# A change to a kernel

A Trainium2 kernel in raw Bass. Each change is traced through the code before it is run; then its result is given, and at the end why.

## The inputs

From the reference program:

~~~python
kernel_name = 'mk_seq_preln_d1_jaxref_r8_e7e0e7'
~~~

The reference program's inputs, by name, type and shape:

~~~text
L0_attn_x: float32 [8, 512, 128]
L0_attn_Wq: float32 [128, 1024]
L0_attn_bq: float32 [1024]
L0_attn_Wkv: float32 [128, 2048]
L0_attn_bkv: float32 [2048]
L0_attn_Wo: float32 [1024, 128]
L0_attn_bo: float32 [128]
L0_ffn_w1s: float32 [128, 512]
L0_ffn_w2s: float32 [128, 512]
L0_ffn_w3s: float32 [512, 128]
L0_ffn_W1: float32 [8, 128, 512]
L0_ffn_W2: float32 [8, 128, 512]
L0_ffn_W3: float32 [8, 512, 128]
L0_ffn_Wg: float32 [128, 8]
~~~

## The kernel

This version passes the check below. Parts that the changes do not touch are left out, as marked.

~~~python
from contextlib import ExitStack
import concourse.bass as bass
from concourse import mybir
F32 = mybir.dt.float32
F32R = mybir.dt.float32r
BF16 = mybir.dt.bfloat16
F16 = mybir.dt.float16
U32 = mybir.dt.uint32
I32 = mybir.dt.int32
ALU = mybir.AluOpType
ACT = mybir.ActivationFunctionType
AX_X = mybir.AxisListType.X
P = 128
BATCH, SEQ, EMB = 8, 512, 128
HEADS, DHEAD = 16, 64
HALF = DHEAD // 2
GROUP = P // HALF
GROUPS = HEADS // GROUP
QT = SEQ // P
UNITS = [[(0, 0), (1, 0), (1, 1)], [(2, k) for k in range(3)], [(3, k) for k in range(4)]]
NU = len(UNITS)
STEPS = GROUP * NU
BSTEPS = GROUPS * STEPS
GW = GROUP * DHEAD
TILES = BATCH * QT
EPS = 1e-5
EXPERTS, INTER = 8, 512
TOKENS = BATCH * SEQ
ROW = EMB + 1
NOBODY = TOKENS
RTILES = TILES + EXPERTS - 1
SLOTS = RTILES * P
CHUNK = INTER // P
RING = 8
AHEAD = 2
NEG = -1e30
# ... lines 37 to 49 stand in the diff
CHUNKS_PER_BATCH = sum(len(chunks_of(i)) for i in range(GROUPS))
assert CHUNKS_PER_BATCH % 2 == 0
def chunk_at(b, hg, kind, last=False):
    n = chunks_before(hg, kind, last)
    return FIRST_CHUNKS + CHUNKS_PER_BATCH * b + n, (FIRST_CHUNKS + n) % 2
def first_chunk(m):
    return m, m % 2
def end_chunk(i):
    m, bank = chunk_at(BATCH - 1, GROUPS - 1, WO, True)
    return m + 1 + i, (bank + 1 + i) % 2
def attention(nc, ctx, x, wqk, wv, wo, bqk, bv, bo, tables, x_res, xn2, logits, xt2_all, zeros_to, consts):
    def sb(name, shape, dt):
        return ctx.enter_context(nc.sbuf_tensor(name, shape, dt))
# ... lines 63 to 69 stand in the diff
    wv_lo = sb("wv_lo", [P, NG, GW], F16)
    wo_hi = sb("wo_hi", [P, 2 * NG, EMB], F16)
    wo_lo = sb("wo_lo", [P, 2 * NG, EMB], F16)
    wo_raw = xn2[:, :, :].rearrange("p t r -> p (t r)")[:, 0:2 * NG * EMB].rearrange("p (g m) -> p g m", m=EMB)
    rope = sb("rope", [P, 2, 2, 2, SEQ], F32)
    bqk_s = sb("bqk_s", [P, NG, 4], F32)
    bv_s = sb("bv_s", [P, 2 * NG], F32)
    bo_s = sb("bo_s", [P, 1], F32)
    ident = consts["ident"]
    ident_b = sb("ident_b", [P, P], BF16)
    causal = sb("causal", [P, P], BF16)
    zero_row = sb("zero_row", [P, ROW], F32)
    bias_col = sb("bias_col", [P, 1], F32)
    acc = sb("acc", [P, SEQ], F32)
    stats = sb("stats", [P, QT, 6], F32)
    mv = sb("mv", [P, QT, 2], F32)
    veps = sb("veps", [P, QT], F32)
    mhalf = sb("mhalf", [P, QT], F32)
    wait_pad = sb("wait_pad", [P, 1], F32)
    rstd = sb("rstd", [P, QT], F32)
    xn = sb("xn", [P, QT, EMB], F32)
    stats2 = sb("stats2", [P, QT, 6], F32)
    mv2 = sb("mv2", [P, QT, 2], F32)
    veps2 = sb("veps2", [P, QT], F32)
    rstd2 = sb("rstd2", [P, QT], F32)
    xn2_t = sb("xn2_t", [P, QT, EMB], F32)
    xt2 = sb("xt2", [P, SEQ], F32)
    wg_s = sb("wg_s", [P, EXPERTS], F32)
    xt_hi = sb("xt_hi", [P, 2, SEQ], F16)
    xt_lo = sb("xt_lo", [P, 2, SEQ], F16)
    k_half = sb("k_half", [P, 2, SEQ], F32)
# ... lines 101 to 109 stand in the diff
    up = sb("up", [P, 2], I32)
    down = sb("down", [P, 2], I32)
    rope_down = sb("rope_down", [P, 1], F32)
    o_up = sb("o_up", [P, 1], F32)
    o_down = sb("o_down", [P, 1], F32)
    w_up, wo_up = (up[:, i:i + 1].bitcast(F32) for i in range(2))
    w_down, wo_down = (down[:, i:i + 1].bitcast(F32) for i in range(2))
    w_pieces = ((wqk_hi, wqk_lo, 0, 1), (wv_hi, wv_lo, 0, 1), (wqk_hi, wqk_lo, 1, 2), (wqk_hi, wqk_lo, 2, NG), (wv_hi, wv_lo, 1, NG))
    def w_piece(k):
        hi, lo, g0, g1 = w_pieces[k]
        first, wide = (0, 4 * P) if hi is wqk_hi else (NG * 4 * P, GW)
        flat = (lambda t: t[:, g0:g1, :, :].rearrange("p g k m -> p (g k m)")) if hi is wqk_hi else (
            lambda t: t[:, g0:g1, :].rearrange("p g m -> p (g m)"))
        return flat(hi), flat(lo), w_raw[:, first + g0 * wide:first + g1 * wide]
    probs = [sb(f"probs{u}", [P, len(UNITS[u]) * P], F32) for u in range(NU)]
    pt_hi = [sb(f"pt_hi{u}", [P, len(UNITS[u]), P], F16) for u in range(NU)]
    pt_lo = [sb(f"pt_lo{u}", [P, len(UNITS[u]), P], F16) for u in range(NU)]
    negmax = sb("negmax", [P, 2, QT, GROUP], F32)
    rowsum = sb("rowsum", [P, 2, QT, GROUP], F32)
    recip = sb("recip", [P, QT, GROUP], F32)
    o_sb = sb("o_sb", [P, QT, GW], F32)
    ot_hi = sb("ot_hi", [P, 2, QT, P], F16)
    ot_lo = sb("ot_lo", [P, 2, QT, P], F16)
    with ExitStack() as pctx:
        ps_s = pctx.enter_context(nc.psum_tensor("ps_s", [P, 2, 512], F32))
        ps_pt = pctx.enter_context(nc.psum_tensor("ps_pt", [P, 2, 512], F32))
        ps_o = pctx.enter_context(nc.psum_tensor("ps_o", [P, 2, 2, GW], F32))
        ps_m = pctx.enter_context(nc.psum_tensor("ps_m", [P, 2, 512], F32))
        in_qkv = sem("in_qkv")
        in_rope = sem("in_rope")
        in_w = sem("in_w")
        in_next = sem("in_next")
        in_x0 = sem("in_x0")
        in_x = sem("in_x")
# ... lines 144 to 146 left out
        wsplit = sem("wsplit")
# ... lines 148 to 151 left out
        chunk = sem("chunk")
# ... lines 153 to 162 left out
        qmul = sem("qmul")
        qad = sem("qad")
        qam = sem("qam")
        radd = sem("radd")
        rhi = sem("rhi")
        rlo = sem("rlo")
        stacked = [sem(f"stacked{h}") for h in range(GROUP)]
        wsum = sem("wsum")
# ... lines 171 to 190 left out
        otd = sem("otd")
# ... lines 192 to 194 left out
        added = sem("added")
        resd = sem("resd")
        block = pctx.enter_context(nc.Block())
        def tiles_of(u):
            blocks = UNITS[u]
            return [(i, slice(P * min(n for n, b in enumerate(blocks) if b[0] == i),
                              P * (1 + max(n for n, b in enumerate(blocks) if b[0] == i))))
                    for i in sorted({b[0] for b in blocks})]
        def place(j):
            return j % NU, (j % STEPS) // NU, (j // STEPS) % 2
        @block.sync
        def _(sp):
            xr = x.rearrange("b (t p) e -> p (b t) e", p=P)
            sp.dma_start(x_res[:, QT:2 * QT, :], xr[:, 0:QT, :]).then_inc(in_x0, 16)
            sp.dma_start(w_raw[:, 0:4 * NG * P], wqk).then_inc(in_qkv, 16)
            sp.dma_start(w_raw[:, 4 * NG * P:4 * NG * P + NG * GW], wv).then_inc(in_qkv, 16)
            sp.dma_start(ident[:, :], tables["ident"]).then_inc(in_qkv, 16)
            sp.dma_start(bqk_s[:, :, :], bqk).then_inc(in_qkv, 16)
            sp.dma_start(rope[:, :, :, :, :], tables["rope"]).then_inc(in_rope, 16)
            for dst, src in ((wo_raw.rearrange("p g m -> p (g m)"), wo), (bv_s[:, :], bv),
                             (bo_s[:, :], bo.rearrange("(e o) -> e o", o=1)), (ident_b[:, :], tables["ident_b"]),
                             (causal[:, :], tables["causal"]), (wg_s[:, :], tables["wg"])):
                sp.dma_start(dst, src).then_inc(in_w, 16)
            next_consts = [name for name in consts if name != "ident"]
            for name in next_consts:
                sp.dma_start(consts[name][:, :], tables[name]).then_inc(in_next, 16)
            sp.dma_start(x_res[:, 2 * QT:, :], xr[:, QT:, :]).then_inc(in_x, 16)
            def stack_head(G, h):
                used = STEPS * (G - 1) + NU * (h + 1)
                if not isinstance(G, int):
                    used = sp.snap(used)
                if h == 0:
                    sp.wait_ge(rlo, 2 * G + 2)
# ... lines 228 to 234 stand in the diff
                    back = bass.AP(tensor=src.tensor, offset=src.offset + 3 * SEQ,
                                   ap=[list(src.ap[0]), [-SEQ, 3], [1, SEQ]])
                    sp.dma_start(low, back).then_inc(stacked[h], 16)
            def save_xn2(b):
                dst = xn2[:, bass.ds(b * QT, QT), 0:EMB] if isinstance(b, int) else xn2_slot(b)
                x_off = b * (P * SEQ) if isinstance(b, int) else sp.snap(b * (P * SEQ))
                sp.wait_ge(ln2, 13 * b + 13)
                sp.dma_start(dst, xn2_t[:, :, :]).then_inc(xn2_saved, 16)
                x_dst = bass.AP(tensor=xt2_all.tensor, offset=x_off, ap=[[SEQ, P], [1, SEQ]])
                sp.wait_ge(xt2d, b + 1)
                sp.dma_start(x_dst, xt2[:, :]).then_inc(xt2_saved, 16)
            def xn2_slot(b):
                full = xn2[:, 0:QT, 0:EMB]
                return bass.AP(tensor=full.tensor, offset=sp.snap(b * (QT * ROW)), ap=[list(a) for a in full.ap])
            def batch(b, last):
                for hg in range(NG - 1 if last else NG):
                    for h in range(GROUP):
                        stack_head(NG * b + hg + 1, h)
                    if hg == 1:
                        save_xn2(b)
            sp.sem_inc(xn2_saved, 16)
            sp.sem_inc(xt2_saved, 16)
            for h in range(GROUP):
                stack_head(0, h)
            sp.wait_ge(const, 7)
            sp.dma_start(zeros_to, zero_row[:, :].rearrange("p (o r) -> p o r", o=1).broadcast_to([P, SLOTS // P, ROW])).then_inc(filled, 16)
            for b in range(BATCH):
                batch(b, b == BATCH - 1)
            save_xn2(BATCH)
            for sm, v in ((xn2_saved, 16 * (BATCH + 2)), (xt2_saved, 16 * (BATCH + 2)), (filled, 16),
                          (in_next, 16 * len(next_consts))):
                sp.wait_ge(sm, v)
        @block.gpsimd
        def _(pool):
# ... lines 269 to 287 left out
                pool.wait_ge(ln2, 13 * b + 9)
                nc.gpsimd.tensor_tensor(rstd2[:, :], veps2[:, :], mhalf[:, :], ALU.pow).then_inc(ln2_rstd, 1)
            def normalised(out, slot, mv, rstd, ln, ln_rstd, n):
                pool.wait_ge(ln_rstd, n + 1)
                xs = x_res[:, bass.ds(slot * QT, QT), :]
                by_row = lambda a: a.unsqueeze(2).broadcast_to([P, QT, EMB])
                nc.gpsimd.tensor_tensor(out[:, :, :], xs, by_row(mv[:, :, 0]), ALU.subtract).then_inc(ln, 2)
                pool.wait_ge(ln, 13 * n + 11)
                nc.gpsimd.tensor_tensor(out[:, :, :], out[:, :, :], by_row(rstd[:, :]), ALU.mult).then_inc(ln, 2)
            def norm_rows(n):
                rstd_of(n)
                pool.wait_ge(xt_h, n)
                normalised(xn, n + 1, mv, rstd, ln, ln_rstd, n)
            def norm2_rows(b):
                rstd2_of(b)
                pool.wait_ge(xn2_saved, 16 * b + 16)
                pool.wait_ge(xt2_saved, 16 * b + 16)
                normalised(xn2_t, b, mv2, rstd2, ln2, ln2_rstd, b)
            def k_products(G):
                for ab in range(2):
                    pool.wait_ge(kbd, 2 * G + ab + 1)
                    nc.gpsimd.tensor_tensor(prod[:, 0, ab, :, :], k_half[:, ab:ab + 1, :].broadcast_to([P, 2, SEQ]),
                                            rope[:, 0, ab, :, :], ALU.mult).then_inc(kmul, 1)
            def q_first(G):
                pool.wait_ge(qad, G - 1)
                pool.wait_ge(radd, 2 * G)
                nc.gpsimd.tensor_tensor(prod[:, 1, 0, :, :], qa_half[:, :].unsqueeze(1).broadcast_to([P, 2, SEQ]),
                                        rope[:, 1, 0, :, :], ALU.mult).then_inc(qam, 1)
            def rotate(G, kq):
                if kq:
                    pool.wait_ge(qam, G)
                pool.wait_ge(qmul if kq else kmul, G + 3 if kq else 2 * G + 2)
                pool.wait_ge(rlo, 2 * (G - 1) + kq + 1)
                nc.gpsimd.tensor_tensor(rot[:, kq, :, :], prod[:, kq, 0, :, :], prod[:, kq, 1, :, :],
# ... lines 322 to 345 stand in the diff
                    norm2_rows(norm2)
# ... lines 347 to 354 stand in the diff
                        group_work(NG * b + hg + 1, b + 1 if hg == 0 and not last else None,
                                   b if hg == 1 else None, not (last and hg == NG - 2))
            rstd_of(0)
            pool.wait_ge(roped, 2)
# ... lines 359 to 364 stand in the diff
        @block.scalar
        def _(act):
# ... lines 367 to 373 stand in the diff
            def xt_high(b, at):
                m, bank = at
                act.wait_ge(chunk, m + 1)
                nc.scalar.copy(xt_hi[:, b % 2, :], ps_m[:, bank, :]).then_inc(xt_h, 1)
            def xt2_copy(b, at):
                m, bank = at
                act.wait_ge(chunk, m + 1)
                act.wait_ge(xt2_saved, 16 * b + 16)
# ... lines 382 to 388 stand in the diff
                if not first:
                    act.wait_ge(kmul, 2 * (G - 1) + ab + 1)
                nc.scalar.activation(k_half[:, ab, :], ps_m[:, bank, :], ACT.Identity, bias=bqk_s[:, hg, ab:ab + 1]).then_inc(kbd, 1)
            def q_bias(G, hg, at):
                m, bank = at
                act.wait_ge(chunk, m + 1)
                act.wait_ge(qam, G - 1)
                nc.scalar.activation(qa_half[:, :], ps_m[:, bank, :], ACT.Identity, bias=bqk_s[:, hg, QA:QA + 1]).then_inc(qad, 1)
            def v_first(G, c, par, at, first):
                m, bank = at
                act.wait_ge(chunk, m + 1)
                if not first:
                    act.wait_ge(pvd, STEPS * (G - 1) + 3)
                nc.scalar.activation(v_parts[:, par, 0, 2 * c:2 * c + 2, :].rearrange("p t d -> p (t d)"), ps_m[:, bank, :],
                                     ACT.Copy, scale=V_DOWN).then_inc(v1, 1)
            def exp(n, j):
                u, h, par = place(j)
                act.wait_ge(maxed, n + 1)
                act.wait_ge(turned, n + 1)
                for i, cols in tiles_of(u):
                    last = nc.scalar.activation(probs[u][:, cols], ps_s[:, j % 2, cols], ACT.Exp, bias=negmax[:, par, i, h:h + 1],
                                                accum_out=rowsum[:, par, i, h:h + 1])
                last.then_inc(expd, 1)
            def pt_high(n, j):
                u = j % NU
                act.wait_ge(turned, n + 4)
                act.wait_ge(pvd, n + 1)
                nc.scalar.copy(pt_hi[u][:, :, :].rearrange("p k q -> p (k q)"),
                               ps_pt[:, j % 2, 0:len(UNITS[u]) * P]).then_inc(pthi, 1)
            def ot_copy(c, at):
                m, bank = at
                act.wait_ge(chunk, m + 1)
                nc.scalar.copy(ot_hi[:, :, 2 * c:2 * c + 2, :].rearrange("p f t q -> p f (t q)"),
                               ps_m[:, bank, :].rearrange("p (f q) -> p f q", f=2)).then_inc(otd, 1)
            def batch(b, last):
                for hg in range(NG):
                    tail = last and hg == NG - 1
                    G = NG * b + hg + 1
                    for t in range(STEPS):
                        j = STEPS * hg + t
                        if not (last and j + 2 >= BSTEPS):
                            exp(BSTEPS * b + j + 2, j + 2)
                        if not (last and j + 1 >= BSTEPS):
                            pt_high(BSTEPS * b + j + 1, j + 1)
                        for c in range(2):
                            if t == SLOT_OF[(OT0, OT1)[c]]:
                                ot_copy(c, chunk_at(b, hg, OT0 + c, last))
                        if not tail:
                            for c in range(2):
                                if t == SLOT_OF[(V01, V23)[c]]:
                                    v_first(G, c, (hg + 1) % 2, chunk_at(b, hg, (V01, V23)[c], last), False)
                        if t == SLOT_OF[QA] and not (last and hg >= NG - 2):
                            q_bias(G + 1, (hg + 2) % NG, chunk_at(b, hg, QA))
                        for kind in (KA, KB):
                            if t == SLOT_OF[kind] and not (last and hg >= NG - 2):
# ... lines 444 to 450 stand in the diff
            for k in range(2):
                w_high(k)
            act.wait_ge(in_rope, 16)
            nc.scalar.activation(rope[:, 0, :, :, :], rope[:, 0, :, :, :], ACT.Copy, scale=rope_down[:, :]).then_inc(roped, 1)
            act.wait_ge(scaled, 2)
            for ab in range(2):
                k_bias(0, ab, 0, first_chunk(1 + ab), True)
            w_high(2)
            for c in range(2):
                v_first(0, c, 0, first_chunk(5 + c), True)
            act.wait_ge(in_w, 96)
            nc.scalar.activation(probs[2][:, :].bitcast(BF16).rearrange("p (g m) -> p g m", m=EMB), wo_raw, ACT.Square,
                                 accum_out=w_sum[:, 1:2]).then_inc(wosum, 1)
            high(0, 0)
            for ab in range(2):
                k_bias(1, ab, 1, first_chunk(8 + ab), False)
            high(0, 1)
            for k in range(3, len(w_pieces)):
                w_high(k)
            act.wait_ge(woscaled, 1)
            nc.scalar.activation(wo_hi[:, :, :], wo_raw, ACT.Copy, scale=wo_up).then_inc(woh, 1)
            exp(0, 0)
            exp(1, 1)
            pt_high(0, 0)
            for b in range(BATCH):
                batch(b, b == BATCH - 1)
            for c in range(2):
                ot_copy(c, end_chunk(c))
            xt2_copy(BATCH, end_chunk(4))
        @block.vector
        def _(dve):
            dve.sem_inc(ptlo, 2)
            dve.sem_inc(normed, 1)
            dve.sem_inc(added, 1)
# ... lines 485 to 509 left out
            def xt_low(b, bank):
                dve.wait_ge(xt_h, b + 1)
                nc.vector.tensor_tensor(xt_lo[:, b % 2, :], ps_m[:, bank, :], xt_hi[:, b % 2, :], ALU.subtract).then_inc(xt_l, 1)
            def q_products(G, ab, hg, at, first):
                m, bank = at
                dve.wait_ge(chunk, m + 1)
                if not first:
                    dve.wait_ge(radd, 2 * G)
                nc.vector.scalar_tensor_tensor(
                    out=prod[:, 1, ab, :, :], in0=ps_m[:, bank, :].rearrange("p (o s) -> p o s", o=1).broadcast_to([P, 2, SEQ]),
                    scalar=bqk_s[:, hg, QA + ab:QA + ab + 1], in1=rope[:, 1, ab, :, :],
                    op0=ALU.add, op1=ALU.mult).then_inc(qmul, 1)
            def scales(k, norm, done, ready):
                dve.wait_ge(done, 1)
                n = [expo[:, k, i:i + 1] for i in range(6)]
                steps = ((n[0], norm.bitcast(I32), 23, None, ALU.arith_shift_right, None),
# ... lines 526 to 530 left out
                for i, (out, src, x, y, op, then) in enumerate(steps):
                    if i:
                        dve.wait_ge(ready, min(i, 4))
                    kinds = {} if then is None else {"op1": then}
                    nc.vector.tensor_scalar(out, src, x, y, op, **kinds).then_inc(ready, 1)
# ... lines 536 to 539 left out
            def w_low(k):
                hi, lo, raw = w_piece(k)
                dve.wait_ge(wsplit_hi, k + 1)
                nc.vector.scalar_tensor_tensor(out=lo, in0=raw, scalar=w_up, in1=hi, op0=ALU.mult, op1=ALU.subtract).then_inc(wsplit, 1)
# ... lines 544 to 569 left out
                    ALU.mult).then_inc(normed, 1)
            def ot_low(G, c, at):
                m, bank = at
                dve.wait_ge(otd, 2 * G + c + 1)
                hi = ot_hi[:, :, 2 * c:2 * c + 2, :].rearrange("p f t q -> p f (t q)")
                nc.vector.tensor_tensor(ot_lo[:, :, 2 * c:2 * c + 2, :].rearrange("p f t q -> p f (t q)"),
                                        ps_m[:, bank, :].rearrange("p (f q) -> p f q", f=2), hi, ALU.subtract).then_inc(otl, 1)
            def accumulate(hg, ordinal, at):
                m, bank = at
                dve.wait_ge(chunk, m + 1)
                if hg == 0:
                    nc.vector.tensor_scalar(acc[:, :], ps_m[:, bank, :], bias_col[:, :], None, ALU.add).then_inc(added, 1)
                else:
                    dve.wait_ge(added, ordinal + 1)
                    nc.vector.tensor_tensor(acc[:, :], ps_m[:, bank, :], acc[:, :], ALU.add).then_inc(added, 1)
            def residual(slot, at):
                m, bank = at
                dve.wait_ge(chunk, m + 1)
                xs = x_res[:, bass.ds(slot * QT, QT), :].rearrange("p t e -> p (t e)")
                nc.vector.scalar_tensor_tensor(out=xs, in0=ps_m[:, bank, :], scalar=o_down[:, :], in1=xs, op0=ALU.mult,
                                               op1=ALU.add).then_inc(resd, 1)
            def batch(b, last):
                for hg in range(NG):
                    tail = last and hg == NG - 1
                    g = NG * b + hg
                    for t in range(STEPS):
                        j = STEPS * hg + t
                        if t == STEPS - 1:
                            normalise(g, 0)
                        if not (last and j + 3 >= BSTEPS):
                            rowmax(BSTEPS * b + j + 3, j + 3)
                        if t == 0:
                            normalise(g - 1, 1)
                        if not (last and j + 1 >= BSTEPS):
                            pt_low(BSTEPS * b + j + 1, j + 1)
                        if t == SLOT_OF[QB] and not tail:
                            q_products(g + 1, 1, (hg + 1) % NG, chunk_at(b, hg, QB), False)
                        if not tail:
                            for c in range(2):
                                if t == SLOT_OF[(V01, V23)[c]]:
                                    v_low(g + 1, c, (hg + 1) % 2, chunk_at(b, hg, (V01, V23)[c], last)[1])
                        for c in range(2):
                            if t == SLOT_OF[OT0 + c]:
                                ot_low(g, c, chunk_at(b, hg, OT0 + c, last))
                        if t == SLOT_OF[WO]:
                            accumulate((hg + NG - 1) % NG, g, chunk_at(b, hg, WO, last))
                        if hg == 1 and t == SLOT_OF[BACK]:
                            residual(b, chunk_at(b, hg, BACK))
                        if t == STEPS - 2:
                            reciprocals(g, hg % 2)
                        if hg == 1:
                            if t == 4:
                                dve.wait_ge(resd, b + 1)
                                nc.vector.memset(wait_pad[:, :], 0.0)
                                ln_stats(b, b, stats2, mv2, ln2)
                        if hg == 2 and t == SLOT_OF[LG]:
# ... lines 626 to 632 stand in the diff
            ln_veps(0, mv, veps, ln, X_UP ** -2)
            ln_apply(1, 0, xn, mv, rstd, ln, ln_rstd)
            scales(0, ps_m[:, 1, 0:1], wnorm, scaling)
            nc.vector.tensor_scalar(rope_down[:, :], w_down, 1.0 / X_UP, None, ALU.mult).then_inc(scaled, 1)
            w_low(0)
            xt_low(0, 0)
            bqk_flat = bqk_s[:, :, :].rearrange("p g k -> p (g k)")
            nc.vector.tensor_scalar(bqk_flat, bqk_flat, w_up, X_UP, ALU.mult, ALU.mult).then_inc(scaled, 1)
            w_low(1)
            dve.wait_ge(in_rope, 16)
            dve.wait_ge(scaled, 1)
            rope_q = rope[:, 1, :, :, :].rearrange("p a h s -> p (a h s)")
            nc.vector.tensor_scalar(rope_q, rope_q, rope_down[:, :], None, ALU.mult).then_inc(roped, 1)
            dve.wait_ge(roped, 2)
            for ab in range(2):
                q_products(0, ab, 0, first_chunk(3 + ab), True)
            w_low(2)
            for c in range(2):
                v_low(0, c, 0, first_chunk(5 + c)[1])
            for kq in range(2):
                dve.wait_ge(qmul if kq else kmul, 2)
                nc.vector.tensor_tensor(rot[:, kq, :, :], prod[:, kq, 0, :, :], prod[:, kq, 1, :, :], ALU.add).then_inc(radd, 1)
# ... lines 655 to 661 stand in the diff
                w_low(k)
            scales(1, ps_s[:, 1, 0:1], wonorm, woscaling)
            nc.vector.tensor_scalar(o_up[:, :], w_up, wo_up, X_UP * V_DOWN, ALU.mult, ALU.mult).then_inc(woscaled, 1)
            nc.vector.tensor_scalar(o_down[:, :], w_down, wo_down, 1.0 / (X_UP * V_DOWN), ALU.mult, ALU.mult).then_inc(woscaled, 1)
            dve.wait_ge(woscaled, 2)
            dve.wait_ge(bsum, 1)
            nc.vector.scalar_tensor_tensor(out=bias_col[:, :], in0=ps_s[:, 0, 0:1], scalar=bo_s[:, :], in1=o_up[:, :],
                                           op0=ALU.add, op1=ALU.mult).then_inc(biased, 1)
            dve.wait_ge(woh, 1)
            nc.vector.scalar_tensor_tensor(out=wo_lo[:, :, :], in0=wo_raw, scalar=wo_up, in1=wo_hi[:, :, :],
                                           op0=ALU.mult, op1=ALU.subtract).then_inc(wol, 1)
            for n in range(3):
                rowmax(n, n)
            pt_low(0, 0)
            dve.wait_ge(in_x, 16)
            for b in range(BATCH):
                batch(b, b == BATCH - 1)
            normalise(NG * BATCH - 1, 1)
            for c in range(2):
                ot_low(NG * BATCH, c, end_chunk(c))
            accumulate(NG - 1, NG * BATCH, end_chunk(2))
            residual(BATCH, end_chunk(3))
            dve.wait_ge(resd, BATCH + 1)
            ln_stats(BATCH, BATCH, stats2, mv2, ln2)
            ln_veps(BATCH, mv2, veps2, ln2, 1.0)
            dve.wait_ge(xn2_saved, 16 * BATCH + 16)
            ln_apply(BATCH, BATCH, xn2_t, mv2, rstd2, ln2, ln2_rstd)
            take_logits(BATCH, end_chunk(5))
        @block.tensor
        def _(pe):
            pe.sem_inc(turned, 3)
            pe.sem_inc(pvd, 3)
            def split3(out, a_hi, a_lo, b_hi, b_lo, start=True, stop=True):
                nc.tensor.matmul(out, a_hi, b_hi, start=start, stop=False)
                nc.tensor.matmul(out, a_hi, b_lo, start=False, stop=False)
                return nc.tensor.matmul(out, a_lo, b_hi, start=False, stop=stop)
            def bank_read(kind, g, hg, b, last):
                order = [(i, k) for i in range(NG) for k in chunks_of(i, last)]
                at = order.index((hg, kind))
# ... lines 701 to 706 left out
                if before in (KA, KB):
                    pe.wait_ge(kbd, 2 * (g + 2) + 1 + before - KA)
                elif before == QA:
                    pe.wait_ge(qad, g + 1)
                elif before == QB:
                    pe.wait_ge(qmul, g + 4)
                elif before in (OT0, OT1):
                    pe.wait_ge(otl, 2 * g + 1 + before - OT0)
                elif before in (V01, V23):
                    pe.wait_ge(v2, 2 * (g + 1) + 1 + before - V01)
                elif before == WO:
                    pe.wait_ge(added, g + 2)
                elif before == BACK:
                    pe.wait_ge(resd, b + 1)
                elif before == LNT:
                    pe.wait_ge(xt_l, b + 2)
                elif before == LN2:
                    pe.wait_ge(xt2d, b + 1)
                elif before == LG:
                    pe.wait_ge(lgd, b + 1)
            def project_qk(kind, hg, bank, x):
                split3(ps_m[:, bank, :], wqk_hi[:, hg, kind, :], wqk_lo[:, hg, kind, :], xt_hi[:, x, :], xt_lo[:, x, :]).then_inc(chunk, 1)
            def project_v(c, hg, bank, x):
                for u in range(2):
                    t = 2 * c + u
                    last = split3(ps_m[:, bank, u * GW:(u + 1) * GW], xt_hi[:, x, t * P:(t + 1) * P], xt_lo[:, x, t * P:(t + 1) * P],
                                  wv_hi[:, hg, :], wv_lo[:, hg, :])
                last.then_inc(chunk, 1)
            def project(kind, G, bank):
                hg, x = G % NG, G // NG % 2
                if kind <= QB:
                    project_qk(kind, hg, bank, x)
                else:
                    project_v(0 if kind == V01 else 1, hg, bank, x)
# ... lines 741 to 766 left out
            def scores(n, j, g):
                u, h, _ = place(j)
                if u == 0:
                    pe.wait_ge(stacked[h], 64 * (g + 1))
# ... lines 771 to 788 left out
            def values(n, j, g):
# ... lines 790 to 795 left out
                for blk, (i, k) in enumerate(UNITS[u]):
                    out = ps_o[:, i // 2, i % 2, h * DHEAD:(h + 1) * DHEAD]
                    for pt, parts in ((pt_hi[u], (0, 1)), (pt_lo[u], (0,))):
                        for v in parts:
                            last = nc.tensor.matmul(out, pt[:, blk, :], v_parts[:, par, v, k, h * DHEAD:(h + 1) * DHEAD],
                                                    start=(k == 0 and pt is pt_hi[u] and v == 0),
                                                    stop=(k == i and pt is pt_lo[u]))
                last.then_inc(pvd, 1)
            def issue(kind, g, hg, b, bank):
                if kind in (KA, KB, QA):
                    if hg == 2:
                        pe.wait_ge(xt_l, b + 2)
                    project(kind, g + 2, bank)
                elif kind in (QB, V01, V23):
                    project(kind, g + 1, bank)
                elif kind in (OT0, OT1):
                    turn_o(kind - OT0, 2 * g + kind - OT0 + 1, bank)
                elif kind == BACK:
                    pe.wait_ge(added, g + 1)
                    turn_back(bank)
                elif kind == LNT:
                    turn_x(b + 1, xn, ln, bank)
                elif kind == LN2:
                    turn_x(b, xn2_t, ln2, bank)
                elif kind == LG:
                    router(b, bank)
            def batch(b, last):
                for hg in range(NG):
                    g = NG * b + hg
                    for t in range(STEPS):
# ... lines 826 to 831 left out
                        wo_bank = chunk_at(b, hg, WO, last)[1]
                        if t == SLOT_OF[WO]:
                            out_project((hg + NG - 1) % NG, 1, wo_bank).then_inc(chunk, 1)
                        for kind in chunks_of(hg, last):
                            if t == SLOT_OF[kind] and kind != WO:
                                bank_read(kind, g, hg, b, last)
                                issue(kind, g, hg, b, chunk_at(b, hg, kind, last)[1])
                        if t == SLOT_OF[WO] - 1:
                            bank_read(WO, g, hg, b, last)
# ... lines 841 to 846 left out
            pe.wait_ge(wsum, 1)
            nc.tensor.matmul(ps_m[:, 1, 0:1], ones_f[:, :], w_sum[:, 0:1], start=True, stop=True).then_inc(wnorm, 1)
            pe.wait_ge(wsplit, 1)
            pe.wait_ge(xt_l, 1)
            project(KA, 0, 1)
            for m, (kind, hg, read, value) in enumerate((
                    (KB, 0, xt_l, 1), (QA, 0, kbd, 1), (QB, 0, kbd, 2), (V01, 0, qmul, 1),
                    (V23, 0, qmul, 2), (QA, 1, v2, 1), (KA, 1, v2, 2), (KB, 1, qmul, 3))):
                if kind == V01:
                    pe.wait_ge(wsplit, 2)
                if kind == QA and hg == 1:
                    pe.wait_ge(wsplit, 3)
                pe.wait_ge(read, value)
                project(kind, hg, m % 2)
# ... lines 861 to 865 left out
            nc.tensor.matmul(ps_s[:, 1, 0:1], ones_f[:, :], w_sum[:, 1:2], start=True, stop=True).then_inc(wonorm, 1)
            pe.wait_ge(wsplit, len(w_pieces))
# ... lines 868 to 887 left out
def mixture(nc, ctx, x_res, xn2, logits, xt2_all, routed, base, w_shared, w_experts, consts, out):
    def sb(name, shape, dt):
        return ctx.enter_context(nc.sbuf_tensor(name, shape, dt))
# ... lines 891 to 893 left out
    WALL = 3 * INTER
# ... lines 895 to 897 left out
    w_raw = sb("w_raw", [P, 2, WALL], F32)
# ... lines 899 to 916 left out
    xt_raw = sb("xt_raw", [P, 2, SEQ], F32)
    xt_hi = sb("fxt_hi", [P, 2, SEQ], F32R)
    xt_lo = sb("fxt_lo", [P, 2, SEQ], F32R)
# ... lines 920 to 980 left out
    def _(sp):
        for v in range(2):
# ... lines 983 to 985 left out
            sp.dma_start(w_raw[:, v, :], w_experts[v]).then_inc(in_w[v], 16)
# ... lines 987 to 990 left out
        def pair(k, last):
            for v in range(2):
                b = 2 * k + v
                if not last:
                    e_off = (b + 2) * (P * WALL)
                    x_off = (b + 3) * (P * SEQ)
                    sp.wait_ge(sxl, b + 1)
                    sp.dma_start(xt_raw[:, v, :], bass.AP(tensor=xt2_all.tensor, offset=x_off, ap=[[SEQ, P], [1, SEQ]])
                                 ).then_inc(in_x[v], 16)
                    sp.wait_ge(wlo, b + 1)
                    sp.dma_start(w_raw[:, v, :], bass.AP(tensor=w_experts.tensor, offset=e_off, ap=[[WALL, P], [1, WALL]])
                                 ).then_inc(in_w[v], 16)
            for v in range(2):
                b = 2 * k + v
                dst, src = base[bass.ds(b * SEQ, SEQ), :], x_res[:, bass.ds((b + 1) * QT, QT), :]
# ... lines 1006 to 1009 left out
                sp.dma_start(dst, src).then_inc(based, 16)
# ... lines 1011 to 1027 left out
    def _(pool):
        nc.gpsimd.memset(yt[:, 1, :], 0.0).then_inc(zero, 1)
        pool.wait_ge(slotted, 2)
        for b in range(BATCH):
# ... lines 1032 to 1036 left out
            for first in range(0, WALL, PIECE):
                part = slice(first, first + PIECE)
                ins = nc.gpsimd.tensor_tensor(we_lo[:, b, part], w_raw[:, b % 2, part], we_hi[:, b, part].bitcast(F32), ALU.subtract)
# ... lines 1040 to 1068 left out
    def _(act):
        act.sem_inc(sye, 2)
        act.wait_ge(in_ws, 16)
        nc.scalar.copy(ws_hi[:, :], ws_raw[:, :]).then_inc(wshi, 1)
        def x_high(k, v):
            act.wait_ge(in_x[v], 16 * k + 16)
            nc.scalar.copy(xt_hi[:, v, :], xt_raw[:, v, :]).then_inc(sxh, 1)
# ... lines 1076 to 1079 left out
        def h_high(s, p):
            act.wait_ge(shm, s + 3)
            act.wait_ge(syc, s + 1)
            nc.scalar.copy(ht_hi[:, p, :], hid[:, p, :]).then_inc(shh, 1)
        def w_high(k, v):
            act.wait_ge(in_w[v], 16 * k + 16)
            e = 2 * k + v
            nc.scalar.copy(we_hi[:, bass.ds(e, 1), :].rearrange("p o w -> p (o w)"), w_raw[:, v, :]).then_inc(whi, 1)
        def y_copy(b, v):
            act.wait_ge(syc, CHUNK * b + CHUNK + 2)
            act.wait_ge(syt, b + 1)
            nc.scalar.copy(yt[:, v, :], ps_y[:, v, :]).then_inc(sye, 1)
# ... lines 1092 to 1111 left out
        def row_high(j, v):
            act.wait_ge(rxt, j + 1)
            nc.scalar.copy(rxt_hi[:, v % 2, :], ps_x[:, 0:P]).then_inc(rxh, 1)
# ... lines 1115 to 1118 left out
        def turned_high(j, v):
            act.wait_ge(rht, j + 1)
            nc.scalar.copy(ht_hi[:, v % 2, :], ps_t[:, :]).then_inc(rhh, 1)
# ... lines 1122 to 1138 left out
    def _(dve):
# ... lines 1140 to 1171 left out
        src, d = 0, 1
        while d < T:
            V.tensor_copy(cum[1 - src][:, :, 0:d], cum[src][:, :, 0:d])
            link(V.tensor_tensor(cum[1 - src][:, :, d:], cum[src][:, :, d:], cum[src][:, :, 0:T - d], ALU.add))
            src, d = 1 - src, 2 * d
        link(V.tensor_tensor(excl[:, :, :], counts, cum[src][:, :, :], ALU.subtract))
        link(V.tensor_scalar(count_i[:, :], cum[src][:, :, T - 1], float(P - 1), None, ALU.add))
# ... lines 1179 to 1371 left out
def build(nc, t, out):
    dram = lambda name, shape: nc.dram_tensor(name, shape, F32, kind="Internal").ap()
    routed = dram("routed", [SLOTS, ROW])
    base = dram("base", [TOKENS, EMB])
    xt2_all = dram("xt2_all", [BATCH + 1, P, SEQ])
    with ExitStack() as ctx:
        sb = lambda name, shape, dt: ctx.enter_context(nc.sbuf_tensor(name, shape, dt))
# ... lines 1379 to 1390 left out
def kernel(**inputs):
# ... lines 1392 to 1397 left out
    def halves(w):
        w = w.reshape(w.shape[0], GROUPS, GROUP, 2, HALF)
        return w.transpose(0, 1, 3, 2, 4).reshape(w.shape[0], GROUPS, 2, P)
    wq, wkv = a["L0_attn_Wq"], a["L0_attn_Wkv"]
    wqk = np.concatenate([halves(wkv[:, :H * D]), halves(wq)], axis=2).reshape(P, -1)
    bqk = np.concatenate([halves(a["L0_attn_bkv"][None, :H * D]), halves(a["L0_attn_bq"][None])], axis=2)
    inv = (np.float32(1.0) / np.float32(10000.0) ** (np.arange(0, D, 2, dtype=np.float32) / np.float32(D))).astype(np.float32)
    ang = np.arange(SEQ, dtype=np.float32)[:, None] * inv[None, :]
# ... lines 1406 to 1431 left out
    t = {k: nc.dram_tensor(k + "_dram", v.shape, _mybir.dt.from_np(v.dtype), kind="ExternalInput").ap() for k, v in arrays.items()}
    out = nc.dram_tensor("out_dram", a["L0_attn_x"].shape, F32, kind="ExternalOutput").ap()
# ... lines 1434 to 1436 left out
~~~

## The check

Each version is built for the chip and then run in the instruction-level simulator with its race detector on. The run must end, and the outputs must be finite and agree with the reference within bounds. A version can fail by a data race, a semaphore race, a deadlock, NaN or inf, wrong values, a read of memory that it has not written, or a refusal by the build. The simulator fills memory that was never written with NaN and refuses most reads of bytes that still belong to an earlier tile. The race detector takes semaphore waits and drains, with what follows from them, as order. Queue order serves between TensorE's matmuls and transposes, except in the row-tile case below; on another engine it does not order a compute instruction's write after an earlier compute instruction's read, whatever the distance. It also counts as data races, when nothing orders them, two engines on one PSUM bank and 32-partition quadrant, reads included; two matmuls from different row tiles of one tiling mode into one bank and quadrant; and two Pool instructions in which different Q7 cores both read or both write the same 16 partitions, the cores being counted from each operand's start partition. A wait on an engine's compute instruction covers its earlier compute instructions. Most reads of SBUF or PSUM bytes last written under another tensor's name are refused, padding included.

## Change 1, to the kernel above

~~~diff
--- before.py
+++ after.py
@@ -37,13 +37,13 @@
 X_UP = 2.0 ** 12
 V_DOWN = 2.0 ** -16
 KA, KB, QA, QB, OT0, OT1, V01, V23, WO, BACK, LNT, LN2, LG = range(13)
-SLOT_OF = {QB: 0, OT0: 1, OT1: 2, LNT: 3, BACK: 3, QA: 4, KA: 5, KB: 6, WO: 8, V01: 9, V23: 10, LN2: 11, LG: 11}
+SLOT_OF = {QB: 0, OT0: 1, OT1: 2, BACK: 3, LNT: 7, QA: 4, KA: 5, KB: 6, WO: 8, V01: 9, V23: 10, LN2: 11, LG: 11}
 FIRST_CHUNKS = 10
 def chunks_of(hg, last=False):
     kinds = [OT0, OT1, WO]
     kinds += [] if last and hg == GROUPS - 1 else [QB, V01, V23]
     kinds += [] if last and hg >= GROUPS - 2 else [KA, KB, QA]
-    kinds += {1: [BACK, LN2], 2: [LG] if last else [LG, LNT]}.get(hg, [])
+    kinds += {1: [BACK, LN2] if last else [BACK, LN2, LNT], 2: [LG]}.get(hg, [])
     return sorted(kinds, key=lambda k: (SLOT_OF[k], -k))
 def chunks_before(hg, kind, last=False):
     return sum(len(chunks_of(i, last)) for i in range(hg)) + chunks_of(hg, last).index(kind)
@@ -63,7 +63,6 @@
     def sem(name):
         return ctx.enter_context(nc.semaphore(name))
     NG = GROUPS
-    w_raw = sb("aw_raw", [P, NG * (4 * P + GW)], F32)
     wqk_hi = sb("wqk_hi", [P, NG, 4, P], F16)
     wqk_lo = sb("wqk_lo", [P, NG, 4, P], F16)
     wv_hi = sb("wv_hi", [P, NG, GW], F16)
@@ -101,9 +100,10 @@
     qa_half = sb("qa_half", [P, SEQ], F32)
     prod = sb("prod", [P, 2, 2, 2, SEQ], F32)
     rot = sb("rot", [P, 2, 2, SEQ], F32)
-    halves = sb("halves", [P, 2, 4, SEQ], F32R)
+    halves = [sb(f"halves{i}", [P, 2, 4, SEQ], F32R) for i in range(2)]
     stack = [sb(f"stack{h}", [P, 3, SEQ], F32R) for h in range(GROUP)]
     v_parts = sb("v_parts", [P, 2, 2, QT, GW], F16)
+    w_raw = halves[1][:, :, :, :].rearrange("p a k s -> p (a k s)").bitcast(F32)[:, 0:NG * (4 * P + GW)]
     w_sum = sb("w_sum", [P, 2], F32)
     ones_f = sb("ones_f", [P, P], F32)
     expo = sb("expo", [P, 2, 6], I32)
@@ -228,7 +228,7 @@
                 if not isinstance(G, int) or G > 0:
                     sp.wait_ge(scored, used)
                 for ab in range(2):
-                    src = halves[HALF * h:HALF * (h + 1), ab, :, :].bitcast(F32)
+                    src = halves[G % 2][HALF * h:HALF * (h + 1), ab, :, :].bitcast(F32)
                     dst = stack[h][HALF * ab:HALF * (ab + 1), :, :].bitcast(F32)
                     sp.dma_start(dst, src[:, 0:3, :]).then_inc(stacked[h], 16)
                     low = stack[h][2 * HALF + HALF * ab:2 * HALF + HALF * (ab + 1), :, :].bitcast(F32)
@@ -322,24 +322,26 @@
                                         ALU.add).then_inc(radd, 1)
             def high(G, kq):
                 pool.wait_ge(radd, 2 * G + kq + 1)
-                if kq == 0:
+                if G == 1:
+                    pool.wait_ge(wsplit, len(w_pieces))
+                if G > 1:
                     for h in range(GROUP):
-                        pool.wait_ge(stacked[h], 64 * G)
-                nc.gpsimd.tensor_copy(halves[:, :, kq, :], rot[:, kq, :, :]).then_inc(rhi, 1)
+                        pool.wait_ge(stacked[h], 64 * (G - 1))
+                nc.gpsimd.tensor_copy(halves[G % 2][:, :, kq, :], rot[:, kq, :, :]).then_inc(rhi, 1)
             def k_low(G):
                 pool.wait_ge(rhi, 2 * G + 1)
-                nc.gpsimd.tensor_tensor(halves[:, :, 3, :], rot[:, 0, :, :], halves[:, :, 0, :].bitcast(F32),
+                nc.gpsimd.tensor_tensor(halves[G % 2][:, :, 3, :], rot[:, 0, :, :], halves[G % 2][:, :, 0, :].bitcast(F32),
                                         ALU.subtract).then_inc(rlo, 1)
             def q_low(G):
                 pool.wait_ge(rhi, 2 * G + 2)
-                nc.gpsimd.tensor_tensor(halves[:, :, 2, :], rot[:, 1, :, :], halves[:, :, 1, :].bitcast(F32),
+                nc.gpsimd.tensor_tensor(halves[G % 2][:, :, 2, :], rot[:, 1, :, :], halves[G % 2][:, :, 1, :].bitcast(F32),
                                         ALU.subtract).then_inc(rlo, 1)
             def group_work(G, norm=None, norm2=None, next_k=True):
-                high(G, 0)
-                k_low(G)
                 rotate(G, 1)
                 high(G, 1)
                 q_low(G)
+                if norm is not None:
+                    norm_rows(norm)
                 if next_k:
                     q_first(G + 1)
                 if norm2 is not None:
@@ -347,8 +349,8 @@
                 if next_k:
                     k_products(G + 1)
                     rotate(G + 1, 0)
-                if norm is not None:
-                    norm_rows(norm)
+                    high(G + 1, 0)
+                    k_low(G + 1)
             def batch(b, last):
                 for hg in range(NG):
                     if not (last and hg == NG - 1):
@@ -359,6 +361,8 @@
             k_products(0)
             k_products(1)
             rotate(1, 0)
+            high(1, 0)
+            k_low(1)
             for b in range(BATCH):
                 batch(b, b == BATCH - 1)
             rstd2_of(BATCH)
@@ -367,7 +371,7 @@
             act.sem_inc(expd, 3)
             act.wait_ge(in_qkv, 64)
             squares = rot[:, :, :, :].rearrange("p k h s -> p (k h s)").bitcast(BF16)
-            nc.scalar.activation(squares[:, 0:NG * (4 * P + GW)], w_raw[:, :], ACT.Square, accum_out=w_sum[:, 0:1]).then_inc(wsum, 1)
+            nc.scalar.activation(squares[:, 0:NG * (4 * P + GW)], w_raw, ACT.Square, accum_out=w_sum[:, 0:1]).then_inc(wsum, 1)
             def w_high(k):
                 hi, _, raw = w_piece(k)
                 nc.scalar.activation(hi, raw, ACT.Copy, scale=w_up).then_inc(wsplit_hi, 1)
@@ -382,7 +386,7 @@
                 nc.scalar.copy(xt2[:, :], ps_m[:, bank, :]).then_inc(xt2d, 1)
             def high(G, kq):
                 act.wait_ge(radd, 2 * G + kq + 1)
-                nc.scalar.copy(halves[:, :, kq, :], rot[:, kq, :, :]).then_inc(rhi, 1)
+                nc.scalar.copy(halves[G % 2][:, :, kq, :], rot[:, kq, :, :]).then_inc(rhi, 1)
             def k_bias(G, ab, hg, at, first):
                 m, bank = at
                 act.wait_ge(chunk, m + 1)
@@ -444,7 +448,7 @@
                                 k_bias(G + 1, kind, (hg + 2) % NG, chunk_at(b, hg, kind), False)
                         if hg == 1 and t == SLOT_OF[LN2]:
                             xt2_copy(b, chunk_at(b, hg, LN2))
-                        if hg == 2 and not last and t == SLOT_OF[LNT]:
+                        if hg == 1 and not last and t == SLOT_OF[LNT]:
                             xt_high(b + 1, chunk_at(b, hg, LNT))
             xt_high(0, first_chunk(0))
             act.wait_ge(scaled, 1)
@@ -626,7 +630,7 @@
                             take_logits(b, chunk_at(b, hg, LG, last))
                         if hg == 0 and t == 3 and not last:
                             ln_stats(b + 2, b + 1, stats, mv, ln)
-                        if hg == 2 and not last and t == SLOT_OF[LNT]:
+                        if hg == 1 and not last and t == SLOT_OF[LNT]:
                             xt_low(b + 1, chunk_at(b, hg, LNT)[1])
             dve.wait_ge(in_x0, 16)
             ln_stats(1, 0, stats, mv, ln)
@@ -655,7 +659,7 @@
             q_products(1, 0, 1, first_chunk(7), False)
             for kq in range(2):
                 dve.wait_ge(rhi, kq + 1)
-                nc.vector.tensor_tensor(halves[:, :, 2 if kq else 3, :], rot[:, kq, :, :], halves[:, :, kq, :].bitcast(F32),
+                nc.vector.tensor_tensor(halves[0][:, :, 2 if kq else 3, :], rot[:, kq, :, :], halves[0][:, :, kq, :].bitcast(F32),
                                         ALU.subtract).then_inc(rlo, 1)
             dve.wait_ge(in_w, 96)
             for k in range(3, len(w_pieces)):
~~~

### Trace

1. The diff in order:
   - `SLOT_OF` and `chunks_of`: LNT moves from hg 2, slot 3 to hg 1, slot 7, and is absent from hg 1 when `last`.
   - `aw_raw` is removed.
   - `halves` becomes two F32R tensors, and `w_raw` becomes a view of `halves[1]`.
   - `stack_head` reads `halves[G % 2]`.
   - Pool `high`, `k_low` and `q_low` use the parity, and `high` new waits.
   - `group_work` runs `high` and `k_low` one group early, and `norm_rows` earlier; the Pool prologue gains `high(1, 0)` and `k_low(1)`.
   - ACT `squares` and `high` follow the new names.
   - `xt_high` and `xt_low` move to hg 1.
   - The DVE prologue uses `halves[0]`.

2. Shapes. GROUPS = 4, GW = 256. `w_raw` needs 4 * 768 = 3072 words and `halves[1]` has 2*4*512 = 4096. SBUF grows by 16384 - 12288 = 4096 bytes per partition; the full total cannot be formed from the printed lines. The weights are written and read under the name `halves1`, so no foreign-name read arises.

3. Does `high(1, 0)` overwrite weights still being read? It waits `wsplit` >= 5, the fifth `w_low`. Each `w_low(k)` waits `wsplit_hi` >= k + 1, and ACT's Square precedes every `w_high`. All three kinds of reader are therefore covered. The DVE increments of `rlo` precede `w_low(3)`, so `rlo` reaches 2 before Pool makes it 3. `rhi` reaches 2 before that as well, through the DVE wait on `rhi`.

4. Reuse for G = 2: `stacked[h]` >= 64, group 0's four DMAs of 16, the last readers of `halves[0]`. G = 17 needs 1024, groups 0..15. The last, G = 31, needs 64 * 30, groups 0..29. Each is the full count, so the reads from the buffer of G - 2 have ended.

5. `rot`: `rotate(G + 1, 0)` waits `rlo` >= 2G + 1, which is `k_low(G)`, now issued a group earlier. `rotate(G, 1)` waits for 2G, which is `q_low(G - 1)`. `group_work(31)` has `next_k` false, and `k_low(31)` was done in `group_work(30)`. The sequence is complete.

6. Could the earlier `norm_rows` block Pool? At hg 0 it needs the DVE statistics of t = 3; `q_first` behind it needs QA of t = 4. For b = 0 it waits `xt_h` >= 1, from the prologue. The printed lines show no cycle.

7. `xt_hi` parity: batch b, hg 1, t = 7 overwrites the half last used for groups up to 4b - 1, whose V projections ran in batch b - 1, hg 2. The wait on the LNT chunk covers those PE instructions.

8. Chunk numbers, non-last. hg 0 has 9 chunks. hg 1 has QB, OT0, OT1, BACK, QA, KA, KB, LNT, WO, V01, V23, LN2 = 12. hg 2 has 10 and hg 3 has 9, total 40, even. `chunk_at` and the PE use the same order, and in hg 1 WO's bank wait falls on KB. Batches 0..6 agree.

9. Last batch, b = 7, base 10 + 280 = 290. With `last` true, hg 1 has 11 chunks, without LNT. Before the change hg 1 was the same for both values of `last`; now it is not. Which callers omit `last`? BACK, QA, KA and KB sit before LNT or in hg 0, so their indices agree. Two callers do not.

10. First: `xt2_copy(b, chunk_at(b, hg, LN2))`. The PE issues LN2 with `last`: n = 9 + 10 = 19, m = 309, bank 1. ACT computes n = 9 + 11 = 20, m = 310, bank 0. That is the QB chunk of hg 2, t = 0. ACT copies a q projection into `xt2`, which is a wrong value.

11. Is that copy also a bank conflict? DVE's step 24 runs `pt_low(25)` before `q_products`. The body of `pt_low` is left out; if it waits for ACT's `pt_high(25)`, behind `xt2_copy`, the copy is ordered before what follows on DVE.

12. Second: `q_products(g + 1, 1, (hg + 1) % NG, chunk_at(b, hg, QB), False)` at b = 7, hg 2. The omitted `last` sums 9 + 12 = 21, so m = 311, bank 1, `chunk` >= 312. The PE put QB at m = 310, bank 0. Chunk 311 in bank 1 is OT0, issued at hg 2, t = 1. DVE thus waits for OT0 and reads its bank.

13. ACT's legitimate reader of that bank is `ot_copy(0, chunk_at(b, hg, OT0, last))`: m = 311, bank 1, also `chunk` >= 312. Does anything order it against `q_products`? ACT's step 25 waits `maxed` 28 + earlier batches' counts, from `rowmax(27)`, which precedes `q_products` in DVE order; its other printed waits are on the PE. DVE's `q_products` waits only on `chunk` and on `radd`. Neither waits for the other. Both read all 128 partitions of `ps_m` bank 1. The Trainium skill's PSUM page says that two engines on one bank and quadrant collide, reads against reads included.

14. Can these points be reached, or do the off-by-one waits hang first? ACT at step 23 has already issued `exp` 25 and `pt_high` 24 and then waits for QB of PE step 24. QB's bank wait is for V23, whose readers are done by step 22. The PE lines 826 to 831 are left out; a hang would need step 24 to wait there for `exp` 26 ahead of QB. OT0's bank wait is `xt2d` >= 8, which the wrong copy still increments. OT0 needs the normalised half from the end of hg 1, already made. DVE has done `rowmax(27)` and `pt_low(25)` before it blocks. Nothing printed closes a cycle.

15. Weighing: `xt2` and the last q products take wrong data, which would show in the output. The unordered ACT and DVE reads of bank 1 should be reported during the run, ahead of that comparison. A hang remains possible through the unseen PE lines. The forecast is a data race in the last batch, on `ps_m` bank 1 between `q_products` and `ot_copy`.

Verdict before the run: it fails with a data race (chance of passing: 3 in 100).

### Result

The version failed with a data race.

~~~text
PsumBankConflict: PSUM bank conflict (core 0): DVE READ(ps_m) and the earlier Activation READ(ps_m) both use PSUM bank 7, partitions 0-31, and nothing orders them: the earlier instruction is Activation instruction #1093 and engine DVE is only synchronized with Activation instructions through #1089.
Prior Instruction I-4816 : ACT TensorCopy wait:S[chunk]>=312 out=[dt.float16@ot_hi_set:[[1024, 128], [512, 2], [1, 256]]] in=[dt.float32@ps_m_set+512:[[1024, 128], [1, 512]]]  update:S[otd]++1
Current Instruction I-7479 : DVE TensorScalarPtr wait:S[radd]>=62 out=[dt.float32@prod_set+3072:[[4096, 128], [1, 1024]]] in=[dt.float32@ps_m_set+512:[[1024, 128], [0, 2], [1, 512]], dt.float32@bqk_s_set+15:[[16, 128], [1, 1]], dt.float32@rope_set+3072:[[4096, 128], [1, 1024]]] op0=AluOpType.add reverse0=False op1=AluOpType.mult reverse1=False apply_transpose=False is_tensor_scalar_addr=False is_scalar_tensor_tensor=True is_tensor_tensor_scan=False negate_second_output=False  update:S[qmul]++1
~~~

## Trying a fix

Steps 12 and 13 found it: the prior instruction is ACT's `ot_copy` with `chunk` >= 312, the current one DVE's `q_products` for group 31 (`radd` >= 62), both at `ps_m` offset 512. Both need `last`; step 10's `xt2_copy` has the same slip.

~~~diff
--- before.py
+++ after.py
@@ -448,5 +448,5 @@
                                 k_bias(G + 1, kind, (hg + 2) % NG, chunk_at(b, hg, kind), False)
                         if hg == 1 and t == SLOT_OF[LN2]:
-                            xt2_copy(b, chunk_at(b, hg, LN2))
+                            xt2_copy(b, chunk_at(b, hg, LN2, last))
                         if hg == 1 and not last and t == SLOT_OF[LNT]:
                             xt_high(b + 1, chunk_at(b, hg, LNT))
@@ -608,5 +608,5 @@
                             pt_low(BSTEPS * b + j + 1, j + 1)
                         if t == SLOT_OF[QB] and not tail:
-                            q_products(g + 1, 1, (hg + 1) % NG, chunk_at(b, hg, QB), False)
+                            q_products(g + 1, 1, (hg + 1) % NG, chunk_at(b, hg, QB, last), False)
                         if not tail:
                             for c in range(2):
~~~

With `last`, LN2 resolves to chunk 309 in bank 1 and QB of hg 2 to chunk 310 in bank 0, as on the PE. The last batch keeps 9, 11, 7 and 3 chunks, so `end_chunk` is unchanged. BACK, QA, KA and KB precede LNT and need nothing. No space or wait count is added. What remains is a fault hidden after this point, in the last two groups or the mixture; a pass is likely. Chance of passing: 91 in 100.

The patched version passed the check.

The run confirms that the `q_products` fault is gone and that nothing else in the check fails; the patched version was not run on a chip. The patch cures: chunk and bank again match what PE issued, with no added wait and no part of the change given up. Of the two instructions in the message only `q_products` lacked `last`; `ot_copy` already passed it, and the other caller that the patch gives it is `xt2_copy`. No run tested the `xt2_copy` hunk alone. `residual` and the QA, KA and KB callers still omit `last`, which is harmless while those kinds precede LNT.

## Why change 1 failed

The deciding rule, stated by the Trainium skill's PSUM page and by the check, is that two engines on one bank and quadrant collide, reads included. Before the change, hg 1 had 11 chunks for either value of `last`, so the omission was harmless. A chip would be harmed (not run): by the code the q product uses OT0's data whatever the timing, and by that page overlapping reads can collide.

The trace in hindsight. The forecast was right; steps 12 and 13, which hold, decided it. The first run got as far as the two reads, which settles step 14's doubt about an earlier hang; that step and step 11 rested partly on left-out lines. Step 10's fault, `xt2_copy` taking chunk 310 for LN2, is real by the code but was not shown by a run of its own.

To carry over. When a change makes a schedule table depend on a flag in a new place, recount the index and bank at every caller that leaves the flag at its default, above all for entries after the one that is now conditional.
